# A change to a kernel

A Trainium2 kernel in Tile for eight cores. Each change is traced through the code before it is run; then its result is given, and at the end why.

## The inputs

From the reference program:

~~~python
kernel_name = 'mk_seq_preln_d1_jaxref_r8_71c02e'
~~~

The reference program's inputs, by name, type and shape, before any split over the cores:

~~~text
L0_attn_x: bfloat16 [2, 1024, 256]
L0_attn_q_kernel: bfloat16 [256, 256]
L0_attn_k_kernel: bfloat16 [256, 64]
L0_attn_v_kernel: bfloat16 [256, 64]
L0_attn_out_kernel: bfloat16 [256, 256]
L0_ffn_gate_w: bfloat16 [60, 256]
L0_ffn_shared_gate_w: bfloat16 [1, 256]
L0_ffn_w13: bfloat16 [60, 352, 256]
L0_ffn_w2: bfloat16 [60, 256, 176]
L0_ffn_se_gate_up_w: bfloat16 [1408, 256]
L0_ffn_se_down_w: bfloat16 [256, 704]
~~~

## The kernel

This version passes the check below. Parts that the changes do not touch are left out, as marked.

~~~python
import numpy as np
import ml_dtypes
import concourse.bass as bass
from concourse import mybir
BF = mybir.dt.bfloat16
F32 = mybir.dt.float32
ACTF = mybir.ActivationFunctionType
OP = mybir.AluOpType
AX = mybir.AxisListType
SP_ = 16
U_ = 3
CAP = SP_ * U_
CT = CAP // 2
JH = 4
NEG = -1.0e30
POSB = 1.0e30
def input_shard_spec():
    return {"L0_attn_x": ("core_a", None, None)}
def bc(ap, axis, n):
    a = ap.unsqueeze(axis)
    shape = list(a.shape)
    shape[axis] = n
    return a.to_broadcast(shape)
def kernel(tc, ins, outs):
# ... lines 25 to 38 left out
    with ExitStack() as es:
        cp = es.enter_context(tc.sbuf_pool(name="consts", bufs=1))
        wp = es.enter_context(tc.sbuf_pool(name="work", bufs=1))
        pp = es.enter_context(tc.sbuf_pool(name="probs", bufs=3))
        nat = es.enter_context(tc.sbuf_pool(name="nat", bufs=1))
        def sb(shape, dt, name):
            return cp.tile(shape, dt, name=name)
        def nb(shape, dt, name):
            return nat.tile(shape, dt, name=name)
        xo = sb([128, 2, 256], BF, "xo")
        xa = cp.tile([128, 8, 256], BF, name="xa", tag="sh1")
        idbt = sb([128, 128], BF, "idbt")
        uppt = sb([128, 128], BF, "uppt")
        padt = sb([1, 66], BF, "padt")
# ... lines 53 to 60 left out
        nc.scalar.dma_start(out=xo[:], in_=x_d[bass.ds((pid_a % 4) * 256, 256), :].rearrange("(p t) f -> p t f", t=2))
        nc.sync.dma_start(out=wqkv[:, :, 256:320], in_=ins["L0_attn_k_kernel"].rearrange("(c p) n -> p c n", p=128))
        nc.sync.dma_start(out=wqkv[:, :, 320:384], in_=ins["L0_attn_v_kernel"].rearrange("(c p) n -> p c n", p=128))
        nc.sync.dma_start(out=wqkv[:, :, 0:256], in_=ins["L0_attn_q_kernel"].rearrange("(c p) n -> p c n", p=128))
        nc.scalar.preload_act_table_set("natural_log_exp_and_others")
        nc.sync.dma_start(out=xa[:, 3:8, :], in_=xav[:, 3:8, :])
        pid = nc.sync.partition_id()
        q_off = (pid % 4) * 256
        nc.sync.dma_start(out=cq[:], in_=qtab_d[bass.ds(q_off, 256), :].rearrange("(p t) f -> p t f", t=2))
        nc.sync.dma_start(out=ck[:], in_=ktab_d[:, :].rearrange("(p k) f -> p k f", k=8))
        idb = idbt[:]
        dif = sb([128, 128], BF, "dif")
        avgt = sb([128, 128], BF, "avgt")
        onest = sb([128, 128], BF, "onest")
        wext = sb([128, 2, 385], BF, "wext")
        nc.gpsimd.iota(dif[:], pattern=[[1, 128]], base=0, channel_multiplier=-1, allow_small_or_imprecise_dtypes=True)
        nc.gpsimd.memset(avgt[:], 1.0 / 256)
        nc.gpsimd.memset(wext[:, :, 256:257], 1.0 / 256)
        nc.gpsimd.memset(gn[:], 0.0)
        nc.sync.dma_start(out=wo[:], in_=ins["L0_attn_out_kernel"].rearrange("(c p) n -> p c n", p=128))
        nc.sync.dma_start(out=padt[:], in_=pad_d[:, :])
        wA = nb([128, 8, 256], BF, "wA")
        wB = nb([128, 8, 256], BF, "wB")
        wC = nb([128, 8, 256], BF, "wC")
        w2n = nb([128, 8, 2, 176], BF, "w2n")
        sg = nb([128, 11, 256], BF, "sgu")
        sdn = nb([128, 2, 704], BF, "sdn")
        nc.gpsimd.memset(wC[:], 0.0)
        e0 = (pid * 15) // 2
        w13 = ins["L0_ffn_w13"]
        w2 = ins["L0_ffn_w2"]
        seg = ins["L0_ffn_se_gate_up_w"]
        nc.sync.dma_start(out=sg[:, 0:5, :], in_=seg[0:640, :].rearrange("(m p) f -> p m f", p=128))
        nc.sync.dma_start(out=sg[:, 5:10, :], in_=seg[704:1344, :].rearrange("(m p) f -> p m f", p=128))
        nc.sync.dma_start(out=sg[0:64, 10, :], in_=seg[640:704, :])
# ... lines 96 to 107 left out
        nc.sync.dma_start(out=wC[64:112], in_=w13[bass.ds(e0, 8), 304:352, :].rearrange("e p f -> p e f"))
        for dh in range(2):
            nc.sync.dma_start(out=w2n[:, :, dh, :], in_=w2[bass.ds(e0, 8), dh * 128:(dh + 1) * 128, :].rearrange("e p f -> p e f"))
        F1 = 2 * JH * CAP
        PIECES = [(0, 1, 2, 3), (4, 5), (6, 7)]
        PIECE_OF = {e: (k, n) for k, es_ in enumerate(PIECES) for n, e in enumerate(es_)}
        xs = [sb([128, 8, F1], BF, f"xs{h}") for h in range(2)]
        xr = [sb([128, 8, F1], BF, f"xr{h}") for h in range(2)]
        yr = [sb([8 * SP_, len(p_) * U_ * 256], BF, f"yr{h}") for h, p_ in enumerate(PIECES)]
        ob = [sb([128, 256], BF, f"ob{i}") for i in range(2)]
        ev = [sb([128, 8, 256], BF, f"ev{i}") for i in range(2)]
        NP = len(PIECES)
        cc = es.enter_context(tc.collective(
            replica_groups=[list(range(8))],
            shared_outs=[b[:] for b in xr + yr + ev], sems=4 + NP))
        kpad = cp.tile([128, 8, 4, 32], BF, name="kpad", tag="shd")
        qpad = sb([128, 2, 4, 4, 32], BF, "qpad")
        vaug = sb([128, 8, 4, 17], BF, "vaug")
        nc.gpsimd.memset(vaug[:, :, :, 16:17], 1.0)
        nc.gpsimd.memset(onest[:], 1.0)
        mhalf = sb([128, 1], F32, "mhalf")
        nc.gpsimd.memset(mhalf[:], -0.5)
        T13 = sb([128, 8, 2, 368], BF, "T13")
        T2a = sb([128, 8, 256], BF, "T2a")
        T2b = sb([112, 8, 256], BF, "T2b")
        SG = sb([128, 2, 11, 128], BF, "SGT")
        SD = sb([128, 6, 256], BF, "SDT")
        GT = sb([128, 2, 66], BF, "GT")
        hs = sb([128, 6, 256], BF, "hs")
        hhi = [sb([112, 8 * CAP], BF, f"hhi{b}") for b in range(2)]
        iot = sb([128, CT, 64], BF, "iot")
        nc.gpsimd.iota(iot[:], pattern=[[1, CT], [0, 64]], base=1, channel_multiplier=0, allow_small_or_imprecise_dtypes=True)
        nc.gpsimd.memset(GT[:, :, 65:66], -1.0 / 256)
        nc.gpsimd.memset(T2b[0:64], 0.0)
        nc.gpsimd.memset(SD[0:64, 5, :], 0.0)
        nc.gpsimd.memset(hs[0:64, 5, :], 0.0)
        for b in range(2):
            nc.gpsimd.memset(hhi[b][0:64], 0.0)
        PE_ACT = {mybir.EngineType.PE, mybir.EngineType.Activation}
# ... lines 147 to 152 left out
        xT = cp.tile([128, 8, 2, 128], BF, name="xT", tag="sh2")
        KT = sb([128, 8, 128], BF, "KT")
        QT = sb([128, 2, 512], BF, "QT")
        kvs = cp.tile([128, 5, 128], F32, name="kvs", tag="sh0")
        q1s = sb([128, 256], F32, "q1s")
        COL = {("q", 0): 0, ("q", 1): 4}
        for kt in range(8):
            COL[("k", kt)] = 1 + kt if kt < 3 else 2 + kt
        def sumsq(col, src):
            nc.scalar.activation(scr[:], src, ACTF.Square, accum_out=ms[:, col:col + 1])
        P0 = tc.tile_pool(name="ps0", bufs=1, space=bass.MemoryType.PSUM)
        p0 = P0.__enter__()
        tpa = p0.tile([128, 3, 2, 128], BF, name="tpa", tag="b0")
        mps = p0.tile([128, 512], F32, name="mps", tag="b1")
        tpo = p0.tile([128, 2, 2, 128], BF, name="tpo", tag="b3")
        tpc = p0.tile([128, 2, 128], BF, name="tpc", tag="b4")
        pq1 = p0.tile([128, 512], F32, name="pq1", tag="b5")
        pka = p0.tile([128, 512], F32, name="pka", tag="b6")
        pq0 = p0.tile([128, 512], F32, name="pq0", tag="b7")
        kva = pka[:, 0:387].rearrange("p (k f) -> p k f", k=3)
        def kv_mm(view, k0, n):
            for k in range(n):
                for c in range(2):
                    nc.tensor.matmul(view[:, k, :], xT[:, k0 + k, c, :], wext[:, c, 256:385],
                                     start=(k == 0 and c == 0), stop=(c == 1), skip_group_check=True)
        def q_mm(dst, i):
            for c in range(2):
                nc.tensor.matmul(dst[:, 0:257], xTo[:, i, c, :], wext[:, c, 0:257], start=(c == 0), stop=(c == 1))
        def kmean(view):
            return view[:, :, 0:1].rearrange("p k o -> p (k o)")
# ... lines 183 to 186 left out
        def bn(i, src):
            bs = wp.tile([128, 6], F32, name=f"bn{i}")
            nc.vector.bn_stats(bs[:], src)
            return bs
        def powers(lo, hi):
            nc.scalar.activation(lt[:, :, lo:hi], st[:, :, lo:hi], ACTF.Ln)
            nc.scalar.activation(rs[:, :, lo:hi], lt[:, :, lo:hi], ACTF.Exp, scale=-0.5)
        def rope_k(k0, n, view, col):
            cs = wp.tile([128, n, 32], F32, name=f"cs{k0}")
            nc.vector.tensor_tensor(cs[:], ck[:, k0:k0 + n, :], bc(rs[:, 1, col:col + n], 2, 32), OP.mult)
            v = view.rearrange("p k (h f) -> p k h f", f=16)
            r1 = wp.tile([128, n, 4, 16], F32, name=f"r1k{k0}")
            r2 = wp.tile([128, n, 4, 16], F32, name=f"r2k{k0}")
            nc.vector.tensor_tensor(r1[:], v, bc(cs[:, :, 0:16], 2, 4), OP.mult)
            nc.vector.tensor_tensor(r2[:, :, :, 0:8], v[:, :, :, 8:16], bc(cs[:, :, 16:24], 2, 4), OP.mult)
            nc.vector.tensor_tensor(r2[:, :, :, 8:16], v[:, :, :, 0:8], bc(cs[:, :, 24:32], 2, 4), OP.mult)
            nc.vector.tensor_tensor(kpad[:, k0:k0 + n, :, 0:16], r1[:], r2[:], OP.add)
        def v_scale(k0, n, view, col):
            rv = bc(rs[:, 0, col:col + n], 2, 64).rearrange("p k (h f) -> p k h f", f=16)
            nc.vector.tensor_tensor(vaug[:, k0:k0 + n, :, 0:16], view.rearrange("p k (h f) -> p k h f", f=16), rv, OP.mult)
        def rope_q(i, v):
            cs = wp.tile([128, 32], F32, name=f"csq{i}")
            nc.vector.tensor_scalar(cs[:], cq[:, i, :], rs[:, 1, COL[("q", i)]:COL[("q", i)] + 1], None, OP.mult)
            r1 = wp.tile([128, 16, 16], F32, name="q1")
            r2 = wp.tile([128, 16, 16], F32, name="q2")
            nc.vector.tensor_tensor(r1[:], v, bc(cs[:, 0:16], 1, 16), OP.mult)
            nc.vector.tensor_tensor(r2[:, :, 0:8], v[:, :, 8:16], bc(cs[:, 16:24], 1, 16), OP.mult)
            nc.vector.tensor_tensor(r2[:, :, 8:16], v[:, :, 0:8], bc(cs[:, 24:32], 1, 16), OP.mult)
            nc.vector.tensor_tensor(
                qpad[:, i, :, :, 0:16].rearrange("p g k f -> p k g f"),
                r1[:].rearrange("p (k g) f -> p k g f", k=4),
                r2[:].rearrange("p (k g) f -> p k g f", k=4), OP.add)
        def k_transpose(tk, k0, n):
            for k in range(n):
                nc.tensor.transpose(tk[:, k, :], kpad[:, k0 + k].rearrange("p k f -> p (k f)"), idb)
            nc.vector.tensor_copy(KT[:, k0:k0 + n, :], tk[:])
        def q_transpose(tq, i, eng):
            for g in range(4):
                nc.tensor.transpose(tq[:, g * 128:(g + 1) * 128], qpad[:, i, g].rearrange("p k f -> p (k f)"), idb)
            evac(eng, QT[:, i, :], tq[:])
        def evac(eng, dst, src):
            if eng is nc.scalar:
                nc.scalar.copy(dst, src)
            else:
                nc.vector.tensor_copy(dst, src)
        def late_k_stats():
            ve = st[:, 0, 5:10]
            nc.vector.tensor_tensor(m2b[:], m2b[:], m2b[:], OP.mult)
            nc.vector.tensor_scalar(ve, ms[:, 5:10], 1.0 / 256, 1e-5, OP.mult, OP.add)
            nc.vector.tensor_reduce(st[:, 1, 5:10], sqk[:, 3:8, :], AX.X, OP.add)
            nc.vector.tensor_tensor(ve, ve, m2b[:, 1:6], OP.subtract)
            nc.vector.tensor_tensor(st[:, 1, 5:10], st[:, 1, 5:10], ve, OP.add)
        def late_q_stats():
            b_ = bn(4, xo[:, 1, :])
            mv1 = wp.tile([128, 2], F32, name="mv1")
            nc.vector.bn_aggr(mv1[:], b_[:])
            nc.vector.tensor_scalar(st[:, 0, 4:5], mv1[:, 1:2], 1e-5, None, OP.add)
            nc.vector.scalar_tensor_tensor(scr[:], q1s[:], 3906.25, q1s[:], OP.mult, OP.mult)
            nc.vector.tensor_reduce(st[:, 1, 4:5], scr[:], AX.X, OP.add)
            nc.vector.tensor_tensor(st[:, 1, 4:5], st[:, 1, 4:5], st[:, 0, 4:5], OP.add)
        order = ExitStack()
        order.enter_context(tc.manual_schedule(engines=PE_ACT | {mybir.EngineType.DVE}))
        if True:
            nc.vector.memset(kpad[:], 0.0)
            nc.vector.tensor_scalar(idbt[:], dif[:], 0.0, None, OP.is_equal)
            nc.vector.memset(qpad[:], 0.0)
            nc.vector.tensor_scalar(uppt[:], dif[:], 0.0, None, OP.is_gt)
            bns = [bn(k, xa[:, k, :]) for k in range(3)]
            for kt in range(3):
                for c in range(2):
                    nc.tensor.transpose(tpa[:, kt, c, :], xa[:, kt, c * 128:(c + 1) * 128], idb)
            nc.scalar.copy(xT[:, 0:3], tpa[:])
            mpk = p0.tile([128, 128], F32, name="mpk", tag="b2")
            for c in range(2):
                nc.tensor.matmul(mpk[:], avgt[:], wqkv[:, c, 256:384], start=(c == 0), stop=(c == 1))
            b_ = bn(3, xo[:, 0, :])
            for c in range(2):
                nc.vector.tensor_tensor(wext[:, c, 257:385], wqkv[:, c, 256:384], mpk[:], OP.subtract)
            for i in range(2):
                for c in range(2):
                    nc.tensor.transpose(tpo[:, i, c, :], xo[:, i, c * 128:(c + 1) * 128], idb)
            nc.scalar.copy(xTo[:], tpo[:])
            for c in range(2):
                nc.tensor.matmul(mps[:, 0:256], avgt[:], wqkv[:, c, 0:256], start=(c == 0), stop=(c == 1))
            kv_mm(kva, 0, 3)
            for k in range(3):
# ... lines 273 to 277 left out
            nc.vector.tensor_reduce(st[:, 1, 1:4], sqk[:, 0:3, :], AX.X, OP.add)
            nc.vector.tensor_tensor(st[:, 1, 1:4], st[:, 1, 1:4], st[:, 0, 1:4], OP.add)
            q_mm(pq0, 0)
            sumsq(COL[("k", 3)], xa[:, 3, :])
            nc.scalar.activation(scr[:], pq0[:, 0:256], ACTF.Square, scale=62.5, accum_out=st[:, 1, 0:1])
            powers(1, 4)
            sumsq(COL[("k", 4)], xa[:, 4, :])
            nc.vector.bn_aggr(mvs[:, 0, :], b_[:])
            nc.vector.tensor_scalar(st[:, 0, 0:1], mvs[:, 0, 1:2], 1e-5, None, OP.add)
            nc.vector.tensor_tensor(st[:, 1, 0:1], st[:, 1, 0:1], st[:, 0, 0:1], OP.add)
            powers(0, 1)
            tpb = p0.tile([128, 4, 2, 128], BF, name="tpb", tag="b2")
            for kt in range(4):
                for c in range(2):
                    nc.tensor.transpose(tpb[:, kt, c, :], xa[:, 3 + kt, c * 128:(c + 1) * 128], idb)
            for c in range(2):
                nc.tensor.transpose(tpc[:, c, :], xa[:, 7, c * 128:(c + 1) * 128], idb)
            nc.scalar.copy(xT[:, 3:7], tpb[:])
            nc.scalar.copy(xT[:, 7], tpc[:])
            sumsq(COL[("k", 5)], xa[:, 5, :])
            rope_k(0, 3, kva[:, :, 1:65], 1)
            pkb = p0.tile([128, 512], F32, name="pkb", tag="b3")
            pkc = p0.tile([128, 512], F32, name="pkc", tag="b4")
            kvb = pkb[:, 0:387].rearrange("p (k f) -> p k f", k=3)
            kvc = pkc[:, 0:258].rearrange("p (k f) -> p k f", k=2)
            tk = p0.tile([128, 3, 128], BF, name="tk", tag="b0")
            tq = p0.tile([128, 512], BF, name="tq", tag="b1")
            for k in range(3):
                nc.tensor.transpose(tk[:, k, :], kpad[:, k].rearrange("p k f -> p (k f)"), idb)
            nc.scalar.copy(KT[:, 0:3, :], tk[:])
            sumsq(COL[("k", 6)], xa[:, 6, :])
            sumsq(COL[("k", 7)], xa[:, 7, :])
            kv_mm(kvb, 3, 3)
            nc.scalar.activation(sqk[:, 3:6, :], kvb[:, :, 1:65], ACTF.Square, scale=125.0)
            kv_mm(kvc, 6, 2)
            nc.scalar.activation(sqk[:, 6:8, :], kvc[:, :, 1:65], ACTF.Square, scale=125.0)
            rope_q(0, pq0[:, 0:256].rearrange("p (h f) -> p h f", f=16))
            nc.vector.tensor_copy(m2b[:, 1:4], kmean(kvb))
            nc.vector.tensor_copy(m2b[:, 4:6], kmean(kvc))
            q_transpose(tq, 0, nc.vector)
            q_mm(pq1, 1)
            nc.scalar.copy(kvs[:, 0:3, :], kvb[:, :, 1:129])
            nc.scalar.copy(kvs[:, 3:5, :], kvc[:, :, 1:129])
            late_k_stats()
            powers(5, 10)
            nc.scalar.copy(q1s[:], pq1[:, 0:256])
            v_scale(0, 3, kva[:, :, 65:129], 1)
        P0.__exit__(None, None, None)
        PA = tc.tile_pool(name="psA", bufs=1, space=bass.MemoryType.PSUM, reuse_waits="tile")
        ps = pm = PA.__enter__()
        MB = [2]
        sumG = sb([128, 65], F32, "sumG")
        def tr(p, off, n, src, rows=128):
            nc.tensor.transpose(p[0:n, off:off + rows], src, idb[0:rows, 0:rows])
        def job_gate():
            def ev_(p, eng):
                for c in range(2):
                    evac(eng, GT[:, c, 0:64].rearrange("p (j d) -> p d j", d=8), p[:, c * 128:c * 128 + 64].rearrange("p (d j) -> p d j", d=8))
                    evac(eng, GT[:, c, 64:65], p[:, c * 128 + 64:c * 128 + 65])
            return [lambda p, c=c: tr(p, c * 128, 128, gn[:, c * 128:(c + 1) * 128]) for c in range(2)], ev_
        def job_w13(e, c):
            cs_ = slice(c * 128, (c + 1) * 128)
            return [lambda p: tr(p, 0, 128, wA[:, e, cs_]), lambda p: tr(p, 128, 128, wB[:, e, cs_]),
                    lambda p: tr(p, 256, 128, wC[0:112, e, cs_], 112)], \
                lambda p, eng: evac(eng, T13[:, e, c, :], p[:, 0:368])
        def job_w2(e):
            def ev_(p, eng):
                evac(eng, T2a[:, e, :], p[:, 0:256])
                evac(eng, T2b[64:112, e, :], p[64:112, 256:512])
            return [lambda p, dh=dh, b=b: tr(p, b * 256 + dh * 128, 128 - 16 * b, w2n[:, e, dh, 64 * b:64 * b + 128 - 16 * b])
                    for b in range(2) for dh in range(2)], ev_
        def job_sg(m0, n):
            return [lambda p, c=c, m=m: tr(p, (c * n + m) * 128, 128, sg[:, m0 + m, c * 128:(c + 1) * 128]) for c in range(2) for m in range(n)], \
                lambda p, eng: evac(eng, SG[:, :, m0:m0 + n, :], p[:, 0:n * 256].rearrange("p (c m q) -> p c m q", c=2, m=n))
        def job_sd(m0):
            def ev_(p, eng):
                if m0 < 4:
                    evac(eng, SD[:, m0:m0 + 2, :], p[:, 0:512].rearrange("p (m q) -> p m q", m=2))
                else:
                    evac(eng, SD[:, 4, :], p[:, 0:256])
                    evac(eng, SD[64:128, 5, :], p[64:128, 256:512])
            return [lambda p, m=m, dh=dh, lo=(m0 + m) * 128 if m0 + m < 5 else 576: tr(p, m * 256 + dh * 128, 128, sdn[:, dh, lo:lo + 128])
                    for m in range(2) for dh in range(2)], ev_
        jobs = [job_gate(), job_sg(0, 2), job_sg(2, 2), job_sg(4, 2), job_sg(6, 2), job_sg(8, 2), job_sg(10, 1)]
# ... lines 362 to 366 left out
        def small_job():
            if jobs:
                t_ = pm.tile([128, 512], BF, name="tw", tag="M", bufs=MB[0])
                trs, ev_ = jobs.pop(0)
                for f in trs:
                    f(t_[:])
                ev_(t_[:], nc.vector)
        def open_batch():
            t_ = ps.tile([128, 6, 512], BF, name="tws", tag="SA")
            room.extend(t_[:, b, :] for b in range(6))
        def work(n):
            for _ in range(n):
                if jobs:
                    if not room:
                        open_batch()
                    v = room.pop(0)
                    trs, ev_ = jobs.pop(0)
                    for f in trs:
                        f(v)
                    batch.append((ev_, v))
        def flush(*engs):
            for a, (ev_, v) in enumerate(batch):
                ev_(v, engs[a % len(engs)])
            batch.clear()
            room.clear()
        x1 = sb([128, 2, 256], F32, "x1")
        xh = sb([128, 2, 256], BF, "xh")
        xhT = sb([128, 2, 256], BF, "xhT")
        D = [sb([128, CT, 64], BF, f"D{i}") for i in range(2)]
        DW = [sb([128, 8, 32, 8], BF, f"DW{i}") for i in range(2)]
        nc.gpsimd.memset(DW[0][:, :, CT:32, :], 0.0)
        nc.gpsimd.memset(DW[1][:, :, 0:32 - CT, :], 0.0)
        mask = sb([128, 2, 64], BF, "mask")
        lg = sb([128, 2, 65], F32, "lg")
        badm = sb([128, 160], BF, "badm")
        flf = sb([1, 1], F32, "flf")
        fli = sb([1, 1], mybir.dt.int32, "fli")
        posm = sb([128, 2, 64], BF, "posm")
        cw = sb([128, 2, 64], BF, "cw")
        sig = sb([128, 2], F32, "sig")
        rstd = sb([128, 2], F32, "rstd")
        nrs = sb([128, 2], F32, "nrs")
        def chain(i, O, exact=False):
            late = i == 1 and not exact
            Ov = O[:, 0:272].rearrange("p (h f) -> p h f", f=17)
            enc = wp.tile([128, 16, 16], BF, name="enc")
            rec = wp.tile([128, 16], F32, name="rec")
            nc.vector.reciprocal(rec[:], Ov[:, :, 16:17].rearrange("p h o -> p (h o)"))
            nc.vector.tensor_tensor(enc[:], Ov[:, :, 0:16], bc(rec[:], 2, 16), OP.mult)
            if not exact:
                bv = badm[:, i * 16:i * 16 + 16]
                b1 = wp.tile([128, 16], BF, name="b1")
                nc.gpsimd.tensor_scalar(b1[:], rec[:], 1e-18, None, OP.is_lt)
                nc.gpsimd.tensor_scalar(bv, rec[:], 1e18, None, OP.is_gt)
                nc.gpsimd.tensor_tensor(bv, bv, b1[:], OP.add)
            yield
            encv = enc[:].rearrange("p h f -> p (h f)")
            te = pm.tile([128, 2, 128], BF, name="te", tag="M", bufs=MB[0])
            for c in range(2):
                nc.tensor.transpose(te[:, c, :], encv[:, c * 128:(c + 1) * 128], idb)
            encT = wp.tile([128, 2, 128], BF, name="encT")
            nc.vector.tensor_copy(encT[:], te[:])
            yield
            pT = pm.tile([128, 2, 128], F32, name="pT", tag="O" if late else "M", bufs=1 if late else MB[0])
            for fc in range(2):
                nc.tensor.matmul(pT[:, fc, :], idb, xTo[:, i, fc, :], start=(fc == 0), stop=False, skip_group_check=True)
            for fc in range(2):
                for c in range(2):
                    nc.tensor.matmul(pT[:, fc, :], wo[:, c, fc * 128:(fc + 1) * 128], encT[:, c, :],
                                     start=False, stop=(c == 1), skip_group_check=True)
            hi = wp.tile([128, 2, 128], BF, name="hi")
            lo = wp.tile([128, 2, 128], BF, name="lo")
            nc.vector.tensor_copy(hi[:], pT[:])
            nc.vector.tensor_tensor(lo[:], pT[:], hi[:], OP.subtract)
            if late:
                emit_x1(i, encT)
            yield
            pg = pm.tile([128, 66], F32, name="pg", tag="O" if late else "M", bufs=1 if late else MB[0])
            nc.tensor.matmul(pg[:], onest[0:1, :], padt[:], start=True, stop=False)
            for k, t_ in enumerate((hi, lo)):
                for c in range(2):
                    nc.tensor.matmul(pg[:], t_[:, c, :], GT[:, c, :], start=False, stop=(k == 1 and c == 1))
            nc.vector.scalar_tensor_tensor(lg[:, i, :], sumG[:], pg[:, 65:66], pg[:, 0:65], OP.mult, OP.add)
            m8 = wp.tile([128, 8], F32, name="m8")
            nc.vector.max(m8[:], lg[:, i, 0:64])
            top = wp.tile([128, 1], F32, name="top")
            nc.gpsimd.tensor_copy(top[:], m8[:, 0:1])
            nc.vector.memset(m8[:, 4:8], NEG)
            rp = wp.tile([128, 64], F32, name="rp")
            nc.vector.match_replace(rp[:], m8[:], lg[:, i, 0:64], POSB)
            nc.vector.tensor_scalar(mask[:, i, :], rp[:], POSB, None, OP.is_equal)
            yield
            pos = pm.tile([128, 64], F32, name="pos", tag="M", bufs=MB[0])
            nc.tensor.matmul(pos[:], uppt[:], mask[:, i, :], start=True, stop=True)
            nc.vector.scalar_tensor_tensor(posm[:, i, :], pos[:], 1.0, mask[:, i, :], OP.add, OP.mult)
            if not exact:
                nc.gpsimd.tensor_scalar(badm[:, 32 + i * 64:96 + i * 64], posm[:, i, :], float(CT), None, OP.is_gt)
            for jh in range(2):
                sl_ = slice(jh * 32, jh * 32 + 32)
                nc.vector.tensor_tensor(D[i][:, :, sl_], iot[:, :, sl_], bc(posm[:, i, sl_], 1, CT), OP.is_equal)
            yield
            if not late:
                emit_x1(i, encT, exact)
                yield
                yield
                emit_xhT(i)
                yield
            nm = wp.tile([128, 1], F32, name="nm")
            pe = wp.tile([128, 64], F32, name="pe")
            sm = wp.tile([128, 1], F32, name="sm")
# ... lines 477 to 480 left out
            nc.vector.tensor_scalar(sig[:, i:i + 1], sig[:, i:i + 1], 1.0, None, OP.add)
            nc.vector.reciprocal(sig[:, i:i + 1], sig[:, i:i + 1])
            nc.vector.reciprocal(sm[:], sm[:])
            nc.vector.tensor_scalar(cw[:, i, :], pe[:], sm[:], None, OP.mult)
            s0 = 0 if i == 0 else 32 - CT
            nc.gpsimd.tensor_tensor(DW[i][:, :, s0:s0 + CT, :].rearrange("p j s d -> p s j d"), D[i][:].rearrange("p s (j d) -> p s j d", d=8),
                                    bc(cw[:, i, :], 1, CT).rearrange("p s (j d) -> p s j d", d=8), OP.mult)
            yield
        def gate_sums():
            q = pm.tile([128, 65], F32, name="sgp", tag="M", bufs=MB[0])
            for c in range(2):
                nc.tensor.matmul(q[:], onest[:], GT[:, c, 0:65], start=(c == 0), stop=(c == 1))
            nc.vector.tensor_copy(sumG[:], q[:])
        def emit_x1(i, encT, exact=False):
            late = i == 1 and not exact
            pj = pm.tile([128, 256], F32, name="pj", tag="M", bufs=MB[0])
            nc.tensor.matmul(pj[:], idb, xo[:, i, :], start=True, stop=False)
            for c in range(2):
                nc.tensor.matmul(pj[:], encT[:, c, :], wo[:, c, :], start=False, stop=(c == 1))
            nmr = wp.tile([128, 1], F32, name="nmr")
            if late:
                s1 = wp.tile([128, 2], F32, name="s1")
# ... lines 503 to 505 left out
                m2 = wp.tile([128, 1], F32, name="mm2")
                nc.gpsimd.tensor_tensor(m2[:], nmr[:], nmr[:], OP.mult)
                v_ = wp.tile([128, 1], F32, name="vv")
                nc.gpsimd.tensor_scalar(v_[:], s1[:, 1:2], 1.0 / 256, 1e-5, OP.mult, OP.add)
                nc.gpsimd.tensor_tensor(v_[:], v_[:], m2[:], OP.subtract)
                l_ = wp.tile([128, 1], F32, name="ll")
# ... lines 512 to 515 left out
            else:
                nc.vector.tensor_copy(x1[:, i, :], pj[:])
                bs = wp.tile([128, 6], F32, name="bs")
                nc.vector.bn_stats(bs[:], x1[:, i, :])
                mv = wp.tile([128, 2], F32, name="mv")
# ... lines 521 to 525 left out
        def emit_xhT(i):
            tx = pm.tile([128, 2, 128], BF, name="tx", tag="M", bufs=MB[0])
            for c in range(2):
                nc.tensor.transpose(tx[:, c, :], xh[:, i, c * 128:(c + 1) * 128], idb)
            nc.vector.tensor_copy(xhT[:, :, i * 128:(i + 1) * 128], tx[:])
        def dispatch_mm(part, p):
            i, jh, c, dh = part
            nc.tensor.matmul(p.rearrange("p (d j s) -> p d j s", d=4, j=JH), xh[:, i, c * 128:(c + 1) * 128],
                             D[i][:].rearrange("p s (j d) -> p d j s", d=8)[:, dh * 4:dh * 4 + 4, jh * JH:jh * JH + JH, :],
                             start=True, stop=True)
        def dispatch_ev(part, p, eng):
            i, jh, c, dh = part
            dst = xs[jh][:].rearrange("p d (c j i s) -> p d c j i s", c=2, j=JH, i=2)[:, dh * 4:dh * 4 + 4, c, :, i, :]
            evac(eng, dst, p.rearrange("p (d j s) -> p d j s", d=4, j=JH))
        def dispatch_early(part, eng=None):
            p = pm.tile([128, 4 * JH * CT], F32, name="dpe", tag="M", bufs=MB[0])
            dispatch_mm(part, p[:])
            dispatch_ev(part, p[:], eng or nc.vector)
        def dispatch_parts(todo, engs):
            p = ps.tile([128, 3, 512], F32, name="dps", tag="S")
            for b, part in enumerate(todo):
                dispatch_mm(part, p[:, b, 0:4 * JH * CT])
            for b, part in enumerate(todo):
                dispatch_ev(part, p[:, b, 0:4 * JH * CT], engs[b % len(engs)])
        units = [(i, kt, kv) for i in range(2) for kt in range(8) for kv in range(4)]
        groups = []
        while sum(map(len, groups)) < 64:
            a = sum(map(len, groups))
            groups.append(units[a:a + 3 - len(groups) % 2])
        Ot = [None, None]
        def emit_s(gi):
            g = groups[gi]
            s = ps.tile([128, 3 - gi % 2, 512], F32, name="s", tag="SB" if gi % 2 else "SA")
            for n, (i, kt, kv) in enumerate(g):
                r = slice(32 * kv, 32 * kv + 16)
                nc.tensor.matmul(s[:, n, :], KT[r, kt, :], QT[r, i, :], start=True, stop=True)
            return s
        def emit_e(g, s):
            p = pp.tile([128, 3, 512], BF, name="p")
            nc.scalar.activation(p[:, 0:len(g)], s[:, 0:len(g)], ACTF.Exp)
            return p
        def emit_pv(todo):
            for (i, kt, kv), p, n in todo:
                if Ot[i] is None:
                    Ot[i] = pm.tile([128, 512], F32, name="O", tag="O")
                for gg in range(4):
                    h = kv * 4 + gg
                    nc.tensor.matmul(Ot[i][:, h * 17:(h + 1) * 17], p[:, n, gg * 128:(gg + 1) * 128],
                                     vaug[:, kt, kv, :], start=(kt == 0 and h == 0), stop=(kt == 7),
                                     skip_group_check=True)
        if True:
            S = {0: emit_s(0), 1: emit_s(1)}
            held = []
            early = [(0, jh, c, dh) for jh in range(2) for c in range(2) for dh in range(2)]
            ch = None
            for gi, g in enumerate(groups):
                p = emit_e(g, S.pop(gi))
                if gi == 0:
                    rope_k(3, 5, kvs[:, :, 0:64], 5)
                elif gi == 5:
                    powers(4, 5)
                if gi + 2 < len(groups):
                    S[gi + 2] = emit_s(gi + 2)
                todo = held + [(u, p, n) for n, u in enumerate(g)]
                held = []
                if gi == 12:
                    held = [x_ for x_ in todo if x_[0][0] == 1]
# ... lines 593 to 597 left out
                elif gi == 1:
                    tk = pm.tile([128, 5, 128], BF, name="tk2", tag="M", bufs=MB[0])
# ... lines 600 to 606 left out
                elif gi == 8:
                    tq = pm.tile([128, 512], BF, name="tq2", tag="M", bufs=MB[0])
                    q_transpose(tq, 1, nc.vector)
                    n = 1
                elif gi == 9:
                    gate_sums()
                    n = 1
                elif gi >= 12:
                    if gi == 12:
                        ch = chain(0, Ot[0])
                    n = 0 if next(ch, "end") == "end" else 1
                    if n == 0:
                        for _ in range(2):
                            if early:
                                dispatch_early(early.pop(0))
                for _ in range(n):
                    small_job()
            ch = chain(1, Ot[1])
            next(ch)
            for _ in range(2):
                if early:
                    dispatch_early(early.pop(0), nc.scalar)
            next(ch)
            while early:
                dispatch_early(early.pop(0), nc.scalar)
            next(ch)
            work(3)
            next(ch)
            work(3)
            flush(nc.scalar)
            next(ch)
            work(6)
            for _ in ch:
                pass
            flush(nc.scalar, nc.vector)
            emit_xhT(1)
            print("jobs left", len(jobs))
        PA.__exit__(None, None, None)
        ps = es.enter_context(tc.tile_pool(name="psS", bufs=2, space=bass.MemoryType.PSUM, reuse_waits="tile"))
        pm = es.enter_context(tc.tile_pool(name="psM", bufs=1, space=bass.MemoryType.PSUM, reuse_waits="tile"))
        MB[0] = 1
        order.close()
        def send(jh):
            n = cc.remote_dma_broadcast_einops(xr[jh][:], xs[jh][:], remote_sem=cc.sems[jh], rearrange="R p S f -> S p R f")
            cc.wait_inc(cc.sems[jh], n, acquire=[xr[jh][:]])
        sh = sb([128, 2, 256], F32, "sh")
        def shared():
            for mp in range(3):
                ms_ = [m for m in (2 * mp, 2 * mp + 1) if m < 5]
                p = ps.tile([128, 2, 512], F32, name="sps", tag="S")
                for a, m in enumerate(ms_):
                    for gu in range(2):
                        for c in range(2):
                            nc.tensor.matmul(p[:, gu, a * 256:(a + 1) * 256], SG[:, c, gu * 5 + m, :], xhT[:, c, :],
                                             start=(a == 0 and c == 0), stop=(c == 1), skip_group_check=True)
                if mp == 2:
                    for c in range(2):
                        nc.tensor.matmul(p[:, 0, 256:512], SG[:, c, 10, :], xhT[:, c, :],
                                         start=False, stop=(c == 1), skip_group_check=True)
                n = len(ms_) * 256
                sl = wp.tile([128, 512], BF, name="sl")
# ... lines 668 to 672 left out
        def shared_down():
            p = pm.tile([128, 2, 256], F32, name="sd", tag="M", bufs=MB[0])
            for i in range(2):
                for m in range(6):
                    nc.tensor.matmul(p[:, i, :], hs[:, m, i * 128:(i + 1) * 128], SD[:, m, :],
                                     start=(i == 0 and m == 0), stop=(m == 5), skip_group_check=True)
            for i in range(2):
                nc.vector.scalar_tensor_tensor(sh[:, i, :], p[:, i, :], sig[:, i:i + 1], x1[:, i, :], OP.mult, OP.add)
        DT = cp.tile([128, 8, 4, 128], BF, name="DT", tag="shd")
        def combine_mats(i):
            p = ps.tile([128, 8, 2, 128], BF, name="dtp", tag="S")
            for j in range(8):
                for b in range(2):
                    nc.tensor.transpose(p[:, j, b, :], DW[i][:, j, b * SP_:(b + 1) * SP_, :].rearrange("p s d -> p (s d)"), idb)
            for h in range(2):
                evac(nc.scalar if h == 1 else nc.vector, DT[:, h * 4:h * 4 + 4, 2 * i:2 * i + 2, :], p[:, h * 4:h * 4 + 4])
        ys = [cp.tile([8 * SP_, len(p_) * U_ * 256], BF, name=f"ys{h}", tag=f"sh{h}") for h, p_ in enumerate(PIECES)]
        NR = 8 * CAP
        def gate_up(e):
            jh, jj = e // JH, e % JH
            xv = xr[jh][:].rearrange("p r (c j s) -> p c j s r", c=2, j=JH)
            p = ps.tile([128, 3, 512], F32, name="eps", tag="S")
# ... lines 695 to 698 left out
            sl = wp.tile([128, 2, NR], BF, name="esl", bufs=2)
            nc.scalar.activation(sl[:, 0, :], p[:, 0, 0:NR], ACTF.Silu)
            nc.scalar.activation(sl[64:112, 1, :], p[0:48, 2, 0:NR], ACTF.Silu)
            h = wp.tile([128, NR], BF, name="eh", bufs=2)
# ... lines 703 to 706 left out
        def down(e, h, hh):
            y0 = pm.tile([8 * SP_, 2, 256], F32, name="y0", tag="O")
            y1 = pm.tile([8 * SP_, 256], F32, name="y1", tag="M", bufs=MB[0])
            for u in range(U_):
                dst = y0[:, u, :] if u < 2 else y1[:]
                sl_ = slice(u * 8 * SP_, (u + 1) * 8 * SP_)
                nc.tensor.matmul(dst, h[:, sl_], T2a[:, e, :], start=True, stop=False)
                nc.tensor.matmul(dst, hh[:, sl_], T2b[:, e, :], start=False, stop=True)
            k, n = PIECE_OF[e]
            yv = ys[k][:].rearrange("p (j u f) -> p j u f", u=U_, f=256)
            nc.scalar.copy(yv[:, n, 0:2, :], y0[:])
            nc.vector.tensor_copy(yv[:, n, 2, :], y1[:])
            if n == len(PIECES[k]) - 1:
# ... lines 720 to 722 left out
        def combine(ks, pc, i):
            todo = [(k, n, e, b) for k in ks for n, e in enumerate(PIECES[k]) for b in range(2)]
            for x_, (k, n, e, b) in enumerate(todo):
                yv = yr[k][:].rearrange("p (j u f) -> p j u f", u=U_, f=256)
                nc.tensor.matmul(pc, DT[:, e, 2 * i + b, :], yv[:, n, i + b, :], start=(x_ == 0), stop=(x_ == len(todo) - 1))
        def make_flag():
            q = pm.tile([1, 160], F32, name="flp", tag="M", bufs=MB[0])
            nc.tensor.matmul(q[:], onest[:, 0:1], badm[:], start=True, stop=True)
            nc.vector.tensor_reduce(flf[:], q[:], AX.X, OP.max)
            nc.vector.tensor_copy(fli[:], flf[:])
        def fallback():
            for i in range(2):
                Of = pm.tile([128, 512], F32, name="Of", tag="O")
                for h in range(16):
                    kv, g = h // 4, h % 4
                    r = slice(32 * kv, 32 * kv + 16)
                    s = ps.tile([128, 2, 512], F32, name="fs", tag="S")
                    for b in range(2):
                        nc.tensor.matmul(s[:, b, :], QT[r, i, g * 128:(g + 1) * 128],
                                         KT[r, b * 4:b * 4 + 4, :].rearrange("p k f -> p (k f)"), start=True, stop=True)
                    mx = wp.tile([128, 1], F32, name="fmx")
                    nc.vector.tensor_reduce(mx[:], s[:].rearrange("p b f -> p (b f)"), AX.X, OP.max)
                    nc.vector.tensor_scalar(mx[:], mx[:], -1.0, None, OP.mult)
                    p = pp.tile([128, 3, 512], BF, name="p")
                    nc.scalar.activation(p[:, 0:2, :], s[:], ACTF.Exp, bias=mx[:])
                    pt = pm.tile([128, 8, 128], BF, name="fpt", tag="M", bufs=MB[0])
                    for k in range(8):
                        nc.tensor.transpose(pt[:, k, :], p[:, k // 4, (k % 4) * 128:(k % 4 + 1) * 128], idb)
                    q = pp.tile([128, 3, 512], BF, name="p")
                    nc.vector.tensor_copy(q[:, 0:2, :].rearrange("p b f -> p (b f)"), pt[:].rearrange("p k f -> p (k f)"))
                    for k in range(8):
                        nc.tensor.matmul(Of[:, h * 17:(h + 1) * 17], q[:, k // 4, (k % 4) * 128:(k % 4 + 1) * 128], vaug[:, k, kv, :],
                                         start=(h == 0 and k == 0), stop=(k == 7), skip_group_check=True)
                for _ in chain(i, Of, exact=True):
                    pass
            shared()
            shared_down()
            cwf = wp.tile([128, 2, 64], F32, name="cwf")
            nc.vector.tensor_tensor(cwf[:], cw[:], mask[:], OP.mult)
            for d in range(8):
                for j in range(d % 2, 8):
                    e = (d * 15) // 2 + j
                    nat_ = pp.tile([128, 3, 512], BF, name="p")
                    nv = nat_[:].rearrange("p b f -> p (b f)")
                    for b, n in enumerate((128, 128, 96)):
                        nc.sync.dma_start(out=nv[0:n, b * 256:(b + 1) * 256], in_=w13[e, b * 128:b * 128 + n, :])
                    for dh in range(2):
                        nc.sync.dma_start(out=nv[:, 768 + dh * 176:944 + dh * 176], in_=w2[e, dh * 128:(dh + 1) * 128, :])
                    tr_ = pp.tile([128, 3, 512], BF, name="p")
                    tv = tr_[:].rearrange("p b f -> p (b f)")
                    for c in range(2):
                        t_ = pm.tile([128, 512], BF, name="ftw", tag="M", bufs=MB[0])
# ... lines 775 to 777 left out
                    t_ = pm.tile([128, 512], BF, name="ftw", tag="M", bufs=MB[0])
# ... lines 779 to 783 left out
                    gu = ps.tile([128, 2, 2, 256], F32, name="fgu", tag="S")
                    for b, n in enumerate((128, 48)):
                        for a in range(2):
                            for c in range(2):
                                lo = c * 352 + a * 176 + b * 128
                                nc.tensor.matmul(gu[0:n, b, a, :], tv[:, lo:lo + n], xhT[:, c, :],
                                                 start=(a == 0 and c == 0), stop=(c == 1), skip_group_check=True)
                    hb = pp.tile([128, 3, 512], BF, name="p")
                    for b, n in enumerate((128, 48)):
                        nc.scalar.activation(hb[0:n, 2, 0:256], gu[0:n, b, 0, :], ACTF.Silu)
                        nc.vector.tensor_tensor(hb[0:n, b, 0:256], hb[0:n, 2, 0:256], gu[0:n, b, 1, :], OP.mult)
                    y = pm.tile([128, 2, 256], F32, name="fy", tag="O")
                    for i in range(2):
                        for b, n in enumerate((128, 48)):
                            nc.tensor.matmul(y[:, i, :], hb[0:n, b, i * 128:(i + 1) * 128], tv[0:n, 704 + b * 256:960 + b * 256],
                                             start=(i == 0 and b == 0), stop=(b == 1), skip_group_check=True)
                    for i in range(2):
                        nc.vector.scalar_tensor_tensor(sh[:, i, :], y[:, i, :], cwf[:, i, j * 8 + d:j * 8 + d + 1], sh[:, i, :], OP.mult, OP.add)
        with tc.manual_schedule(engines=PE_ACT):
# ... lines 803 to 809 left out
            while jobs:
                t_ = ps.tile([128, 6, 512], BF, name="tws", tag="S")
# ... lines 812 to 825 left out
            for i in range(2):
                pc = ps.tile([128, 256], F32, name="pc", tag="S")
                combine([0, 1], pc[:], i)
                nc.vector.tensor_tensor(sh[:, i, :], pc[:], sh[:, i, :], OP.add)
            outv = out_d.rearrange("b (r p t) f -> t p (b r) f", r=4, p=128)
        with tc.If(bad > 0, preferred_fallthrough_block=False, label="exact"):
            with tc.manual_schedule(engines=PE_ACT | {mybir.EngineType.DVE}):
                fallback()
# ... lines 834 to 836 left out
        with tc.manual_schedule(engines=PE_ACT):
            for i in range(2):
                pc = ps.tile([128, 256], F32, name="pcl", tag="S")
# ... lines 840 to 845 left out
~~~

## The check

Each version is built for the chip and then run in the instruction-level simulator with its race detector on. The run must end, and the outputs must be finite and agree with the reference within bounds. A version can fail by a data race, a semaphore race, a deadlock, NaN or inf, wrong values, a read of memory that it has not written, or a refusal by the build. The simulator fills memory that was never written with NaN and refuses most reads of bytes that still belong to an earlier tile. Tile gives a tile its slot at its first write; tiles of one tag take their slots in the order in which the code first writes them, while other ready work may be reordered; a deadlock over slots is found when the kernel is built. The race detector takes semaphore waits and drains, with what follows from them, as order. Queue order serves between TensorE's matmuls and transposes, except in the row-tile case below; on another engine it does not order a compute instruction's write after an earlier compute instruction's read, whatever the distance. It also counts as data races, when nothing orders them, two engines on one PSUM bank and 32-partition quadrant, reads included; two matmuls from different row tiles of one tiling mode into one bank and quadrant; and two Pool instructions in which different Q7 cores both read or both write the same 16 partitions, the cores being counted from each operand's start partition. A wait on an engine's compute instruction covers its earlier compute instructions. Most reads of SBUF or PSUM bytes last written under another tensor's name are refused, padding included.

## Change 1, to the kernel above

~~~diff
--- before.py
+++ after.py
@@ -75,6 +75,8 @@
         wext = sb([128, 2, 385], BF, "wext")
         nc.gpsimd.iota(dif[:], pattern=[[1, 128]], base=0, channel_multiplier=-1, allow_small_or_imprecise_dtypes=True)
         nc.gpsimd.memset(avgt[:], 1.0 / 256)
+        wrm = sb([128, 512], BF, "wrm")
+        nc.gpsimd.memset(wrm[:], 0.0)
         nc.gpsimd.memset(wext[:, :, 256:257], 1.0 / 256)
         nc.gpsimd.memset(gn[:], 0.0)
         nc.sync.dma_start(out=wo[:], in_=ins["L0_attn_out_kernel"].rearrange("(c p) n -> p c n", p=128))
@@ -122,8 +124,9 @@
             shared_outs=[b[:] for b in xr + yr + ev], sems=4 + NP))
         kpad = cp.tile([128, 8, 4, 32], BF, name="kpad", tag="shd")
         qpad = sb([128, 2, 4, 4, 32], BF, "qpad")
-        vaug = sb([128, 8, 4, 17], BF, "vaug")
-        nc.gpsimd.memset(vaug[:, :, :, 16:17], 1.0)
+        vaug = sb([128, 8, 4, 32], BF, "vaug")
+        nc.gpsimd.memset(vaug[:], 1.0)
+        idf = sb([128, 128], F32, "idf")
         nc.gpsimd.memset(onest[:], 1.0)
         mhalf = sb([128, 1], F32, "mhalf")
         nc.gpsimd.memset(mhalf[:], -0.5)
@@ -244,13 +247,18 @@
             nc.vector.scalar_tensor_tensor(scr[:], q1s[:], 3906.25, q1s[:], OP.mult, OP.mult)
             nc.vector.tensor_reduce(st[:, 1, 4:5], scr[:], AX.X, OP.add)
             nc.vector.tensor_tensor(st[:, 1, 4:5], st[:, 1, 4:5], st[:, 0, 4:5], OP.add)
+        def warm(n, dst):
+            for _ in range(n):
+                nc.tensor.matmul(dst, avgt[:], wrm[:], start=True, stop=True)
         order = ExitStack()
         order.enter_context(tc.manual_schedule(engines=PE_ACT | {mybir.EngineType.DVE}))
         if True:
             nc.vector.memset(kpad[:], 0.0)
             nc.vector.tensor_scalar(idbt[:], dif[:], 0.0, None, OP.is_equal)
             nc.vector.memset(qpad[:], 0.0)
+            nc.vector.tensor_copy(idf[:], idbt[:])
             nc.vector.tensor_scalar(uppt[:], dif[:], 0.0, None, OP.is_gt)
+            warm(4, pq0[:])
             bns = [bn(k, xa[:, k, :]) for k in range(3)]
             for kt in range(3):
                 for c in range(2):
@@ -292,6 +300,7 @@
                     nc.tensor.transpose(tpb[:, kt, c, :], xa[:, 3 + kt, c * 128:(c + 1) * 128], idb)
             for c in range(2):
                 nc.tensor.transpose(tpc[:, c, :], xa[:, 7, c * 128:(c + 1) * 128], idb)
+            warm(3, pq1[:])
             nc.scalar.copy(xT[:, 3:7], tpb[:])
             nc.scalar.copy(xT[:, 7], tpc[:])
             sumsq(COL[("k", 5)], xa[:, 5, :])
@@ -408,11 +417,25 @@
         nrs = sb([128, 2], F32, "nrs")
         def chain(i, O, exact=False):
             late = i == 1 and not exact
-            Ov = O[:, 0:272].rearrange("p (h f) -> p h f", f=17)
+            if exact:
+                Ov = O[:, 0:272].rearrange("p (k g f) -> p k g f", k=4, g=4)
+            else:
+                ots = wp.tile([128, 512], F32, name="ots")
+                if late:
+                    nc.scalar.copy(ots[:, 0:256], O[:, 0:256])
+                    nc.vector.tensor_copy(ots[:, 256:512], O[:, 256:512])
+                else:
+                    nc.vector.tensor_copy(ots[:], O[:])
+                yield
+                o2 = pm.tile([128, 4, 128], F32, name="o2", tag="M", bufs=MB[0])
+                for g in range(4):
+                    nc.tensor.transpose(o2[:, g, :], ots[:, g * 128:(g + 1) * 128], idf[:])
+                Ov = o2[:].rearrange("p g (k f) -> p k g f", f=32)
             enc = wp.tile([128, 16, 16], BF, name="enc")
             rec = wp.tile([128, 16], F32, name="rec")
-            nc.vector.reciprocal(rec[:], Ov[:, :, 16:17].rearrange("p h o -> p (h o)"))
-            nc.vector.tensor_tensor(enc[:], Ov[:, :, 0:16], bc(rec[:], 2, 16), OP.mult)
+            recv = rec[:].rearrange("p (k g) -> p k g", k=4)
+            nc.vector.reciprocal(recv, Ov[:, :, :, 16:17].rearrange("p k g o -> p k (g o)"))
+            nc.vector.tensor_tensor(enc[:].rearrange("p (k g) f -> p k g f", k=4), Ov[:, :, :, 0:16], bc(recv, 3, 16), OP.mult)
             if not exact:
                 bv = badm[:, i * 16:i * 16 + 16]
                 b1 = wp.tile([128, 16], BF, name="b1")
@@ -568,11 +591,8 @@
             for (i, kt, kv), p, n in todo:
                 if Ot[i] is None:
                     Ot[i] = pm.tile([128, 512], F32, name="O", tag="O")
-                for gg in range(4):
-                    h = kv * 4 + gg
-                    nc.tensor.matmul(Ot[i][:, h * 17:(h + 1) * 17], p[:, n, gg * 128:(gg + 1) * 128],
-                                     vaug[:, kt, kv, :], start=(kt == 0 and h == 0), stop=(kt == 7),
-                                     skip_group_check=True)
+                nc.tensor.matmul(Ot[i][32 * kv:32 * kv + 32, :], vaug[:, kt, kv, :], p[:, n, :], start=(kt == 0), stop=(kt == 7),
+                                 skip_group_check=True)
         if True:
             S = {0: emit_s(0), 1: emit_s(1)}
             held = []
@@ -622,6 +642,7 @@
                 for _ in range(n):
                     small_job()
             ch = chain(1, Ot[1])
+            next(ch)
             next(ch)
             for _ in range(2):
                 if early:
@@ -751,7 +772,7 @@
                     q = pp.tile([128, 3, 512], BF, name="p")
                     nc.vector.tensor_copy(q[:, 0:2, :].rearrange("p b f -> p (b f)"), pt[:].rearrange("p k f -> p (k f)"))
                     for k in range(8):
-                        nc.tensor.matmul(Of[:, h * 17:(h + 1) * 17], q[:, k // 4, (k % 4) * 128:(k % 4 + 1) * 128], vaug[:, k, kv, :],
+                        nc.tensor.matmul(Of[:, h * 17:(h + 1) * 17], q[:, k // 4, (k % 4) * 128:(k % 4 + 1) * 128], vaug[:, k, kv, 0:17],
                                          start=(h == 0 and k == 0), stop=(k == 7), skip_group_check=True)
                 for _ in chain(i, Of, exact=True):
                     pass
~~~

### Trace

1. The diff, in order.
 - `wrm` [128,512] BF is added to `consts` and zeroed by Pool.
 - `vaug` grows from 17 to 32 columns per head and is memset whole. `idf` [128,128] F32 is new.
 - `warm(n, dst)` issues matmuls of `avgt` and `wrm`; DVE copies `idbt` to `idf`; `warm(4, pq0[:])` writes tag b7.
 - `warm(3, pq1[:])` writes tag b5.
 - `chain`: the non-exact path copies `O` to `ots` (`work`), yields, transposes into `o2` (tag M) and builds a four-dimensional `Ov`. The exact path keeps 17-column heads.
 - `emit_pv`: one matmul per unit, into partitions 32kv to 32kv+31 of `Ot[i]`.
 - One extra `next(ch)` for chain 1.
 - The fallback slices `vaug` to `0:17`.

2. Warm matmuls. `avgt` and `wrm` are memset by Pool before the manual section, so the PE read has a producer under the right name. The operands are [128,128] and [128,512] BF and the output is 512 fp32, exactly one bank. Could the zeros survive in `pq0` or `pq1`? `q_mm` later writes `dst[:, 0:257]` with `start=(c == 0)`, which clears the bank's bits and overwrites; the readers take only `0:256`. Tags b7 and b5 hold no other printed tile, so no slot order changes. Both writers are TensorE with full rows, so queue order is enough.

3. `idf`. DVE writes `idbt` by `is_equal` and then copies it to fp32. Both are on the tracked tile, so the read after write gets its wait. The PE uses `idf` only in `chain`, much later.

4. `vaug`. `nc.gpsimd.memset(vaug[:], 1.0)` now covers columns 0:16, which `v_scale` also writes. Could the memset land after `v_scale`? It comes earlier in the code on the same tile, so DVE waits on Pool by the write-after-write dependency. Columns 16 to 31 stay 1.0: column 16 is the denominator, 17 to 31 duplicate it, and all 32 are written before any read.

5. `emit_pv` geometry. lhsT is `vaug[:, kt, kv, :]`, K=128 and M=32; rhs is `p[:, n, :]`, 512 columns. The output is [32,512] F32 at partitions 0, 32, 64 or 96. The Trainium skill, on TensorE, allows column tiles at those starts with the output's start partition choosing the tile. All have the same row tile, so the row-tile collision rule is not met.

6. Accumulation. Units run i, then kt, then kv. Unit 0 (kt 0, kv 0) starts quadrant 0; units 1, 2, 3 start quadrants 1, 2, 3; unit 4 (kt 1, kv 0) adds. Does the start at kv=1 wipe the bits of kv=0? The Trainium skill's PSUM page gives the zero region as the bank times the quadrants written, so quadrant 0 keeps its bits. Unit 31 (kt 7, kv 3) ends i=0. Group 12 holds units 30, 31, 32; unit 32 is the first of i=1 and goes to `held`. Order inside each quadrant is kept. Each quadrant has 32 written rows, so all 128 by 512 elements of `O` are defined.

7. Slot of tag O. `Ot[1]` is first written when `held` is emitted, after group 12. `chain(0, Ot[0])` gets its first `next` in group 12, and that step contains `nc.vector.tensor_copy(ots[:], O[:])`, the only read of `Ot[0]`. So the release precedes the write that needs it. For chain 1 the two copies come in the first `next`, before `pT` takes tag O. No cycle appears.

8. The late copies. `nc.scalar.copy(ots[:, 0:256], O[:, 0:256])` and `nc.vector.tensor_copy(ots[:, 256:512], O[:, 256:512])` read one bank from two engines. Is this a bank conflict? Disjoint columns do not help, since collisions are per bank and quadrant, reads included. Tile, however, serializes any same-bank pair of two engines within one tensor, and both reads go through the one tile `O`. The printed `kvb` shows the same shape: ACT's Square and copy and DVE's `kmean(kvb)` share bank b3. The dependency tracker supplies the order here.

9. `o2`. Four transposes of `ots[:, g*128:...]`, F32 in, F32 identity, F32 out, 128 columns each: 2048 bytes, one bank. The skill's PSUM page says transposes write their input dtype. If each one sets `first_mm`, only bits are cleared, not the earlier results, and nothing accumulates.

10. Tag M. Two slots in this section. Step order is `o2` written, read by the reciprocal and multiply, then a yield, a small job, `te`. The readers of each M tile are emitted directly after its writes, so the next first write can always obtain a slot. With MB=1 only the exact path runs `chain`, and it skips `o2`.

11. Indices. `ots` partition 32k+f and column g*128+q become `o2[q, g, 32k+f]`. `Ov[p,k,g,f]` therefore holds head k*4+g, the same numbering as the old h = kv*4+gg. `recv` is [128,4,4], `bc(recv, 3, 16)` is [128,4,4,16], and `enc` viewed as (k g) f matches. Merging `(g o)` with o of size 1 leaves a g stride of 128. The multiply has one PSUM tensor input and one SBUF input, as DVE allows, with three free dims like `rope_k`. `rec[:]` keeps its flat order for `badm`. In the exact path `(k g f)` of 272 gives f=17, matching the sliced `vaug`.

12. Yield counts. There are 26 groups; chain 0 now yields ten times instead of nine, in groups 12 to 21. Groups 22 to 25 find "end" and dispatch 4 × 2 = 8 parts, exactly the length of `early`. Any rest would be drained by the `while early` loop. One more small job runs before the tail; `work` and `flush` tolerate an empty list. For chain 1 the added `next` absorbs the new yield, so later steps stay where they stood.

13. `ots` reuse. Chain 1 writes the slot after chain 0's transposes read it, on a tracked release. Both halves are written before the transposes. Growth per partition is 1024 + 960 + 512 + 2048 = 4544 bytes. The printed large tiles come to somewhat under 200 KiB against about 208 usable; left-out allocations prevent a full total, but they look small.

14. Weighing. No printed line leaves a read unproduced, a group wrongly started or a slot cycle. The riskiest new access is the ACT and DVE pair reading bank O in the late chain, closed by same-tile bank serialization. Next is the quadrant-wise `start`, closed by the zero-region rule. The space sum leaves a small doubt. The forecast is a pass.

Verdict before the run: it passes the check (chance of passing: 85 in 100).

### Result

The version passed the check.

## Why change 1 passed

A near version deadlocked:

~~~text
concourse.bass_interp.DeadlockException: Deadlock detected!
Tile pq0_227 (needed by I-286, InstMatmult from kernel.py::183) is waiting for a slot of tag 'b7' of pool 'ps0' (bufs=1); all of that tag's slots are held by wps_232.
If the tiles on a line above must be live at the same time, raise bufs= for their tag or give some of them another tag.
Core 0, ins I-287, InstMatmult from kernel.py::183 deadlocked waiting for instruction I-286, InstMatmult from kernel.py::183 to start in instruction I-287
Core 0, ins I-289, InstActivation from kernel.py::291 deadlocked waiting for instruction I-287, InstMatmult from kernel.py::183 to complete in instruction I-289
[cut]
~~~

From that version to this one:

~~~diff
--- before.py
+++ after.py
@@ -248,8 +248,7 @@
             nc.vector.tensor_reduce(st[:, 1, 4:5], scr[:], AX.X, OP.add)
             nc.vector.tensor_tensor(st[:, 1, 4:5], st[:, 1, 4:5], st[:, 0, 4:5], OP.add)
-        wps = p0.tile([128, 512], F32, name="wps", tag="b7")
-        def warm(n):
+        def warm(n, dst):
             for _ in range(n):
-                nc.tensor.matmul(wps[:], avgt[:], wrm[:], start=True, stop=True)
+                nc.tensor.matmul(dst, avgt[:], wrm[:], start=True, stop=True)
         order = ExitStack()
         order.enter_context(tc.manual_schedule(engines=PE_ACT | {mybir.EngineType.DVE}))
@@ -260,5 +259,5 @@
             nc.vector.tensor_copy(idf[:], idbt[:])
             nc.vector.tensor_scalar(uppt[:], dif[:], 0.0, None, OP.is_gt)
-            warm(4)
+            warm(4, pq0[:])
             bns = [bn(k, xa[:, k, :]) for k in range(3)]
             for kt in range(3):
@@ -302,5 +301,5 @@
             for c in range(2):
                 nc.tensor.transpose(tpc[:, c, :], xa[:, 7, c * 128:(c + 1) * 128], idb)
-            warm(3)
+            warm(3, pq1[:])
             nc.scalar.copy(xT[:, 3:7], tpb[:])
             nc.scalar.copy(xT[:, 7], tpc[:])
@@ -327,5 +326,4 @@
             q_transpose(tq, 0, nc.vector)
             q_mm(pq1, 1)
-            warm(1)
             nc.scalar.copy(kvs[:, 0:3, :], kvb[:, :, 1:129])
             nc.scalar.copy(kvs[:, 3:5, :], kvc[:, :, 1:129])
~~~

The near version broke at the slot of tag `b7` in pool `ps0`, which has `bufs=1`. In the near version `wps = p0.tile([128, 512], F32, name="wps", tag="b7")` shared that tag with `pq0`, and its matmuls were called three times: `warm(4)`, `warm(3)` and `warm(1)`.

The first call gives `wps` the slot. `q_mm(pq0, 0)` comes next on that tag, but `wps` is still written afterwards by `warm(3)` and `warm(1)`, so its release lies behind `pq0`'s first write in the PE's scheduled order. The message says this: `pq0_227` waits for a slot of `b7`, "all of that tag's slots are held by wps_232". The instructions that need `pq0` cannot start, and the later warm calls that would free `wps` stand behind them.

In the passing version no `wps` exists. `nc.tensor.matmul(dst, avgt[:], wrm[:], start=True, stop=True)` writes into `pq0[:]` and `pq1[:]`, which are the only printed tiles of `b7` and `b5` and take those slots at their first write. The warm calls thus become early writes of the tile that uses the bank anyway, and no second tile competes. The zeros vanish because `q_mm` starts with `start=(c == 0)` over columns 0:257, and the readers take 0:256. The rule comes from the message and from the code's `bufs=1`.

On a chip. No chip run of this version is shown, and a pass in the simulator leaves that open.

The trace in hindsight. Step 2 decided it: "Tags b7 and b5 hold no other printed tile, so no slot order changes." That is the difference from the near version, and the `start=(c == 0)` argument closes the leftover zeros.

Step 12's count, "4 × 2 = 8 parts", holds. Ten yields fill groups 12 to 21, and the printed loop calls `dispatch_early` twice wherever `next(ch, "end")` returns "end", in groups 22 to 25; the groups alternate 3 and 2, so 64 units make 26 groups. No step of the trace is found false.

The pass settles the doubt over ACT and DVE reading one bank of `O`, the quadrant starts, and the partial space sum of step 13, which rested on left-out allocations.

To carry over. When filler matmuls are added to a PSUM pool with `bufs=1`, check whether their target tile shares a tag with another tile that must be written between the filler's first and last use.
